# A change to a kernel

A Trainium2 kernel in raw Bass. Each change is traced through the code before it is run; then its result is given, and at the end why.

## The inputs

From the reference program:

~~~python
kernel_name = 'mk_conv_preact_d2_conv_nhwc128_1a83eb'
~~~

The reference program's inputs, by name, type and shape:

~~~text
x: float32 [4, 32, 128, 128]
L0_conv_norm1_w: float32 [1]
L0_conv_norm1_b: float32 [1]
L0_conv_Kcw: float32 [1, 32, 32, 17, 2]
L0_conv_Ksw: float32 [32, 1]
L0_conv_Qcw: float32 [1, 32, 32, 17, 2]
L0_conv_Qsw: float32 [32, 1]
L0_conv_Vcw: float32 [1, 32, 32, 17, 2]
L0_conv_Vsw: float32 [32, 1]
L0_conv_Pcw: float32 [32, 1, 64, 33, 2]
L0_conv_Psw: float32 [1, 32]
L0_conv_attn_w: float32 [1]
L0_conv_attn_b: float32 [1]
L0_conv_norm2_w: float32 [1]
L0_conv_norm2_b: float32 [1]
L0_conv_m0cw: float32 [1, 1, 64, 33, 2]
L0_conv_m0sw: float32 [1, 1]
L0_conv_m1cw: float32 [1, 1, 64, 33, 2]
L0_conv_m1sw: float32 [1, 1]
L0_conv_mon_w: float32 [1]
L0_conv_mon_b: float32 [1]
L1_conv_weight_real: float32 [32, 32, 128, 65]
L1_conv_weight_imag: float32 [32, 32, 128, 65]
~~~

## The kernel

This version passes the check below. Parts that the changes do not touch are left out, as marked.

~~~python
import math
import numpy as np
import concourse.bass as bass
from concourse import mybir
from contextlib import ExitStack
F32 = mybir.dt.float32
ALU = mybir.AluOpType
ACT = mybir.ActivationFunctionType
AX = mybir.AxisListType
NB, NT, NHD = 4, 32, 32
HH = WW = 128
NI = NB * NT
NG = 32
KW, KH = 33, 64
M2 = KW * KH
KP = 64 + KW
ROOT2 = math.sqrt(2.0)
COLS = ((0, 8), (8, 16), (16, 24), (24, KW))
ROWS = ((1, 2), (3, 4), (5, 6), (7, 8), (0,))
RW, RH = 17, 32
NUN = 3 * RW + 1
NCH = NUN // 4
GI = 8
NGRP = NI // GI
GPB = NT // GI
EPS = 1e-5
KWF = WW // 2 + 1
CB = 2
NBLK = (KW + 1) // CB
MB = CB * KH
PB = 4
NCK = NHD // PB
SL = 2
NCHK = HH // 2 // SL
SM = SL * KWF
NP = HH // 2
SCALARS = ["norm1_w", "norm1_b", "attn_w", "attn_b", "norm2_w", "norm2_b", "m0sw", "m1sw", "mon_w", "mon_b"]
def constants():
    c = {}
    n = np.arange(128)
    k = np.concatenate([np.arange(32), np.arange(-32, 0)])
    j = np.arange(KW)
    ph = 2 * np.pi * np.outer(n, k) / 128
    c["fh"] = np.concatenate([np.cos(ph), -np.sin(ph)], 1) / 128
# ... lines 45 to 50 stand in the diff
    c["cw"][0:KW], c["cw"][64:KP] = wt * np.cos(th).T, -wt * np.sin(th).T
    c["ident"] = np.eye(128)
    head = np.arange(NHD)
    c["selk"] = (head[:, None, None] == (4 * np.arange(NCK)[:, None] + np.arange(128)[None, :] % 4)[None]).reshape(NHD, -1) * 1.0
    c["ones"] = np.ones((128, 128))
    b = np.arange(128) // 32
    c["bmean"] = (b[:, None] == b[None, :]) / 32.0
    c["sel"] = (np.arange(128)[:, None] == 32 * np.arange(4)[None, :]) * 1.0
    c["gmean"] = (n[:, None] // 4 == n[None, :] // 4) / 4.0
    def sym(rows_in, rows_out):
        m = np.zeros((2, len(rows_in), 2, len(rows_out)))
        for a, ki in enumerate(rows_in):
            for o, ko in enumerate(rows_out):
                for s in (0, 1):
                    if ki == ko:
                        m[s, a, s, o] += 0.5
                    if ki == -ko:
                        m[s, a, s, o] += 0.5 if s == 0 else -0.5
        return m.reshape(2 * len(rows_in), 2 * len(rows_out))
    c["sym"] = sym(k, k)
    kr = np.concatenate([np.arange(16), np.arange(-16, 0)])
    c["symv"] = sym(kr, k)
    c["symr"] = sym(kr, kr)
    cm = np.zeros((NUN, RH))
    for f in range(3):
        cm[f * RW:f * RW + RW] = 64 * 2.0
        cm[f * RW] = 64 * np.where(kr == -16, 2.0, 1.0)
    cm = cm.reshape(NCH, 128).T
    c["cm"] = cm
    wg = np.zeros((128, KW))
    inside = (k >= -16) & (k < 16)
    for kw in range(KW):
        if kw == 0:
            w = np.where(np.abs(k) <= 16, 0.0, 1.0)
            wg[:, 0] = np.concatenate([w, np.where(k == -32, 0.0, w)])
        elif kw < 32:
            w = np.where(inside, 0.0, 2.0) if kw < RW else np.full(64, 2.0)
            wg[:, kw] = np.concatenate([w, w])
    c["wg"] = 64 * wg
    s = sym(k, k)
    r = list(k).index(-32)
    s[:, r] = 0
    s[:, 64 + r] = 0
    s[r, r] = 1
    c["ny"] = 64 * (s @ s.T)
    ka, kb = np.arange(65), np.arange(1, 64)
    c["qh"] = np.concatenate([np.cos(2 * np.pi * np.outer(n, ka) / 128), np.sin(2 * np.pi * np.outer(n, kb) / 128)], 1) / 128
    kf = np.arange(KWF)
    tf = 2 * np.pi * np.outer(n, kf) / 128
    cc, ss = np.cos(tf) / 128, np.sin(tf) / 128
    c["wide"] = np.concatenate([ss, cc, -ss, -cc], 1)
    th1 = 2 * np.pi * np.outer(np.arange(1, 65), n) / 128
    even, odd = np.cos(th1), -np.sin(th1)
    flip = (-1.0) ** n
    even[62], odd[62] = (1 + flip) / 2, (1 - flip) / 2
    t63 = 2 * np.pi * 63 * n / 128
    even[63], odd[63] = np.cos(t63), -np.sin(t63)
    c["eo"] = np.concatenate([even, odd], 0)
    cf = np.zeros((4, 32, 128))
    for f in range(4):
        for m in range(16):
            kw = 4 * m + f
            wf = 1.0 if kw == 0 else 2.0
            cf[f, m] = wf * np.cos(2 * np.pi * kw * n / 128)
            cf[f, 16 + m] = -wf * np.sin(2 * np.pi * kw * n / 128)
    cf[0, 16] = np.cos(np.pi * n)
    c["cf"] = cf.reshape(128, 128)
    return {k2: np.ascontiguousarray(v, dtype=np.float32) for k2, v in c.items()}
def bc(ap, dim, n):
    v = ap.unsqueeze(dim)
    shape = list(v.shape)
    shape[dim] = n
    return v.broadcast_to(shape)
class Chain:
    def __init__(self, eng, sem):
        self.eng, self.sem, self.n = eng, sem, 0
    def link(self, ins):
        self.n += 1
        ins.then_inc(self.sem, 1)
        self.eng.wait_ge(self.sem, self.n)
# ... lines 131 to 146 left out
def wait(eng, sem, value):
    if not (isinstance(value, int) and value <= 0):
        eng.wait_ge(sem, value)
# ... lines 150 to 156 left out
def build(nc, a, c, out):
# ... lines 158 to 162 left out
    xs = dram("xs", (NI, 2 * KW, KH))
# ... lines 164 to 170 left out
    ys = dram("ys", (NI, 2 * KW, KH))
# ... lines 172 to 177 left out
    def sem(name):
        assert name not in names
        names.add(name)
        h = nc.alloc_semaphore(name=name)
        if name not in POOL_TRANSFERS:
            held.append(h)
        return h
    with top:
        def keep(name, shape):
            return top.enter_context(nc.sbuf_tensor(name, shape, F32))
        fh = keep("fh", [128, 128])
        fw1 = keep("fw1", [128, 2 * KW])
        fw2 = keep("fw2", [128, 2 * KW])
# ... lines 191 to 199 left out
        kept = [("fh", fh), ("fw1", fw1), ("fw2", fw2), ("eh", eh), ("cw", cw), ("ident", ident),
                ("ones", ones), ("bmean", bmean), ("sel", sel), ("sym", sym)]
        scalar = {n: sc[:, i:i + 1] for i, n in enumerate(SCALARS)}
        vnames = {}
        mt = keep("mt", [128, NI])
        pa = keep("pa", [128, KW, 2, KH])
# ... lines 206 to 209 left out
        yall = keep("yall", [128, NI, WW])
        xa = yall[:, :, :].rearrange("p i w -> p (i w)")
# ... lines 212 to 221 left out
        wvn = att.enter_context(nc.sbuf_tensor("wvn", [2 * NHD, 3, KW, KH], F32))
        with ExitStack() as p1:
            def sb(name, shape):
                return p1.enter_context(nc.sbuf_tensor(name, shape, F32))
# ... lines 226 to 228 left out
            yb = sb("yb", [128, 2, 2, GI, KH])
            xst = sb("xst", [2 * KW, 2, GI, KH])
# ... lines 231 to 237 left out
            praw = room[0:NHD, 0:2 * M2].rearrange("n (h k z) -> n h k z", h=KH, k=KW)
# ... lines 239 to 251 left out
            symv = sb("symv", [2 * RH, 2 * KH])
# ... lines 253 to 255 left out
            f2 = [pb(f"f2_{i}", [2 * KW, GI * KH]) for i in range(2)]
            pg = pb("pg", [128, 512])
            pw = pb("pw", [128, 512])
# ... lines 259 to 262 left out
            s_e1 = sem("h_transform_copied")
            s_f2 = sem("w_transform_done")
            s_e2 = sem("w_transform_copied")
# ... lines 266 to 287 left out
            def _(sp):
# ... lines 289 to 300 left out
                full, rest = (NBLK - 1) * MB, KH
                sp.dma_start(wvn[NHD:2 * NHD].rearrange("n r w h -> n (r w h)"), wvn[0:NHD].rearrange("n r w h -> n (r w h)")).then_inc(s_wv, 16)
                for n, k in enumerate(POOL_K):
# ... lines 304 to 310 left out
            def _(pool):
                def store(b):
                    for u in range(GPB):
                        g = GPB * b + u
                        pool.wait_ge(s_e2, g + 1)
# ... lines 316 to 318 left out
                for q in s_xs:
                    pool.wait_ge(q, 16 * NGRP // 2)
            @block.scalar
            def _(act):
                for n, t in kept:
                    act.dma_start(t[:, :], c[n]).then_inc(s_const, 16)
                for i, n in enumerate(SCALARS):
# ... lines 326 to 329 left out
                for i, n in enumerate(("Ksw", "Qsw", "Vsw", "Psw")):
# ... lines 331 to 333 left out
                for i, n in enumerate(("Kcw", "Qcw", "Vcw")):
                    act.dma_start(kvq[:, i, :], a["L0_conv_" + n].rearrange("a n h w r -> (a n) (h w r)")).then_inc(s_w, 16)
                for i, n in enumerate(("m0cw", "m1cw")):
# ... lines 337 to 342 left out
                def copy_w(b, u):
                    g = GPB * b + u
                    act.wait_ge(s_f2, g + 1)
                    wait(act, s_xs[u % 2], 16 * nth(b, u))
                    act.activation(xst[:, u % 2], f2[u % 2][:, :].rearrange("m (i k) -> m i k", i=GI),
                                   ACT.Copy).then_inc(s_e2, 1)
                def copy(b):
                    for u in range(GPB):
                        g = GPB * b + u
                        act.wait_ge(s_f1, g + 1)
                        wait(act, s_f2, g - 1)
                        act.activation(yb[:, u % 2], f1[u % 2][:, :].rearrange("w (i r k) -> w r i k", i=GI, r=2),
                                       ACT.Copy, scale=rt[:, 0, b:b + 1]).then_inc(s_dc, 1)
                        act.wait_ge(s_dc, g + 1)
                        act.activation(yb[:, u % 2, 0, :, 0:1], yb[:, u % 2, 0, :, 0:1],
                                       ACT.Identity, bias=rt[:, 1, b:b + 1]).then_inc(s_e1, 1)
# ... lines 359 to 366 left out
            def _(pe):
# ... lines 368 to 377 left out
                for i in range(2):
                    for r in range(2):
                        o = 64 * (2 * i + r)
                        m = nc.tensor.matmul(pw[64:64 + KW, o:o + 64], mst[:, i, :, r], ident[64:128, 64:128], start=True, stop=True)
# ... lines 382 to 384 left out
                for i in range(3):
                    m = nc.tensor.transpose(pw[0:2 * RH, 32 * i:32 * i + 32],
# ... lines 387 to 389 left out
                nc.tensor.matmul(pw[0:NHD, 128:192], colt[:, 0, :], symr[:, :], start=True, stop=True)
                nc.tensor.matmul(pw[0:NHD, 192:256], colt[:, 1, :], symr[:, :], start=True, stop=True)
                nc.tensor.matmul(pw[0:NHD, 256:384], colt[:, 2, :], symv[:, :], start=True, stop=True).then_inc(s_sy, 1)
                def w_transform(b, u):
                    g = GPB * b + u
                    pe.wait_ge(s_e1, g + 1)
                    wait(pe, s_e2, g - 1)
                    for r, f in enumerate((fw1, fw2)):
# ... lines 398 to 400 left out
                    m.then_inc(s_f2, 1)
                def transform(b):
                    for u in range(GPB):
                        g = GPB * b + u
                        pe.wait_ge(s_xd[u], 16 * (b + 1))
                        wait(pe, s_e1, g - 1)
                        for i in range(GI):
                            m = nc.tensor.matmul(f1[u % 2][:, 128 * i:128 * i + 128],
                                                 xd[:, u, WW * i:WW * i + WW], fh[:, :], start=True, stop=True)
# ... lines 410 to 422 left out
            def _(dve):
# ... lines 424 to 440 left out
                ch.link(V.tensor_tensor(gs[:, 2, :], gs[:, 1, :], gs[:, 2, :], ALU.subtract))
# ... lines 442 to 454 left out
                V.tensor_copy(mtr, pw[64:64 + KW, 0:256].rearrange("w (m r h) -> w m r h", m=2, r=2)).then_inc(s_mtr, 1)
                dve.wait_ge(s_ct, 1)
                V.tensor_copy(colt[:, :, :], pw[0:2 * RH, 0:96].rearrange("m (i n) -> m i n", i=3)).then_inc(s_cts, 1)
# ... lines 458 to 461 left out
                ch.link(V.tensor_scalar(tmpg[:, 0, :], tmpg[:, 0, :], v1("mean"), None, ALU.subtract))
# ... lines 463 to 472 left out
                ch.link(V.tensor_tensor(v1("beta"), scalar["norm1_b"], v1("beta"), ALU.subtract))
# ... lines 474 to 483 left out
                for i in range(2):
                    s = V.tensor_copy(kq[:, i, :, 0, :], pw[0:NHD, 128 + 64 * i:192 + 64 * i].rearrange("n (r h) -> n r h", r=2))
                ch.link(V.tensor_copy(vf[:, :, 0, :], pw[0:NHD, 256:384].rearrange("n (r h) -> n r h", r=2)))
                for i in range(2):
                    ch.link(V.tensor_scalar(kq[:, i, 0], kq[:, i, 0], hs[:, i:i + 1], None, ALU.add))
                K, Q = kq[:, 0], kq[:, 1]
                ch.link(V.memset(gg[:, 3 * RW:NUN], 0.0))
                t0, t1 = kvq[:, 0, 0:RW * RH].rearrange("n (w h) -> n w h", w=RW), kvq[:, 1, 0:RW * RH].rearrange("n (w h) -> n w h", w=RW)
                ch.link(V.tensor_tensor(t0, Q[:, 0], K[:, 0], ALU.mult))
                ch.link(V.tensor_tensor(t1, Q[:, 1], K[:, 1], ALU.mult))
                gr = gg[:, 0:RW]
                ch.link(V.tensor_tensor(gr, t0, t1, ALU.add))
                ch.link(V.tensor_tensor(t0, Q[:, 1], K[:, 0], ALU.mult))
                ch.link(V.tensor_tensor(t1, Q[:, 0], K[:, 1], ALU.mult))
                ch.link(V.tensor_tensor(t0, t0, t1, ALU.subtract))
                V.tensor_tensor(gg[:, RW:2 * RW], gr, t0, ALU.subtract)
# ... lines 500 to 506 left out
                ch.link(V.tensor_tensor(wt[:, 0], wt[:, 0], pr[:, 1], ALU.subtract))
# ... lines 508 to 511 left out
                V.tensor_tensor(wvn[0:NHD, 1], wt[:, 1], wvn[0:NHD, 0], ALU.subtract)
# ... lines 513 to 524 left out
        with ExitStack() as p2:
            def sb(name, shape):
                return p2.enter_context(nc.sbuf_tensor(name, shape, F32))
# ... lines 528 to 545 left out
            tp = [pb(f"tp{i}", [128, 512]) for i in range(2)]
# ... lines 547 to 557 left out
            xsum = sb("xsum", [128, KW, KH])
# ... lines 559 to 585 left out
            def _(sp):
# ... lines 587 to 591 left out
                main = xns[0:(NBLK - 1) * NI * 3 * MB].rearrange("(q i r v h) -> i r v q h", q=NBLK - 1, r=3, v=CB, h=KH)
                tail = xns[(NBLK - 1) * NI * 3 * MB:].rearrange("(i r h) -> i r h", r=3, h=KH)
# ... lines 594 to 608 left out
            def _(act):
                act.wait_ge(s_xt, 16)
                act.activation(xt[:, RW:KW], xt[:, RW:KW], ACT.Copy, scale=v1("alpha")).then_inc(s_xh, 1)
                act.wait_ge(s_fac, 1)
                act.activation(xr[:, 1, 0:RW], xr[:, 0, 0:RW], ACT.Copy)
                act.activation(xr[:, 1, RW:2 * RW], xr[:, 0, 2 * RW:3 * RW], ACT.Copy, scale=-1.0)
                act.activation(xr[:, 1, 2 * RW:3 * RW], xr[:, 0, RW:2 * RW], ACT.Copy, scale=-1.0).then_inc(s_fac2, 1)
                def region(k):
                    for v in range(2):
                        i = 2 * k + v
                        act.wait_ge(s_r, i + 1)
                        act.activation(xrm[:, v, k, :], tp[v][:, 0:NI], ACT.Copy).then_inc(s_rc, 1)
                def gram_copies(kw):
                    act.wait_ge(s_t, kw + 1)
                    wait(act, s_gr, kw - 1)
                    act.activation(xg[:, kw % 2, 0, :], tg[kw % 2][:, 0:NI], ACT.Copy).then_inc(s_tc, 1)
                    if kw < KW - 1:
                        act.activation(xg[:, kw % 2, 1, :], tg[kw % 2][:, 0:NI], ACT.Copy, scale=wg[:, kw:kw + 1]).then_inc(s_tw, 1)
                    else:
                        act.wait_ge(s_ny, 1)
                        act.activation(xg[:, kw % 2, 1, :], pny[:, 0:NI], ACT.Copy).then_inc(s_tw, 1)
# ... lines 630 to 640 left out
            def _(pe):
                def region(k):
                    for v in range(2):
                        wait(pe, s_rc, 2 * k + v - 1)
                        nc.tensor.transpose(tp[v][:, 0:NI], xr[:, v, 4 * k:4 * k + 4].rearrange("p c h -> p (c h)"), ident[:, :]).then_inc(s_r, 1)
# ... lines 646 to 684 left out
                nc.tensor.transpose(tp[0][:, 0:NI], ad[:, :], ident[:, :]).then_inc(s_at, 1)
                pe.wait_ge(s_atc, 1)
                nc.tensor.matmul(tp[1][:, 0:1], at[:, :], v1("beta"), start=True, stop=True).then_inc(s_cb, 1)
            @block.vector
            def _(dve):
# ... lines 690 to 716 left out
                V.tensor_tensor(sco[:, :, :], sco[:, :, :], bc(mx[:, :], 2, NT), ALU.subtract).then_inc(s_mx, 1)
# ... lines 718 to 732 left out
                V.tensor_copy(at[:, :], tp[0][:, 0:NI]).then_inc(s_atc, 1)
# ... lines 734 to 736 left out
                ch.link(V.tensor_copy(v1("cbeta"), tp[1][:, 0:1]))
# ... lines 738 to 752 left out
        with ExitStack() as p3:
            def sb(name, shape):
                return p3.enter_context(nc.sbuf_tensor(name, shape, F32))
# ... lines 756 to 765 left out
            pw = [pb(f"pw{i}", [128, 512]) for i in range(4)]
# ... lines 767 to 780 left out
            def width(blk):
                return MB if blk < NBLK - 1 else KH
# ... lines 783 to 816 left out
            def _(act):
                for blk in range(NBLK):
# ... lines 819 to 823 left out
                    act.activation(a0[:, u, 0:m], acc[u][:, 0:m], ACT.Copy).then_inc(s_a0, 1)
# ... lines 825 to 827 left out
            def _(pe):
                def spread(t):
# ... lines 830 to 832 left out
                    nc.tensor.matmul(pw[t % 4][:, 0:3 * m].rearrange("p (r m) -> p r m", r=3), selk[g, k, :],
                                     wvn[g, :, CB * blk:CB * blk + m // KH, :].rearrange("n r w h -> n r (w h)"), start=True, stop=True).then_inc(s_w3, 1)
# ... lines 835 to 861 left out
            def _(dve):
                V = nc.vector
                def combine(blk):
                    u, m = blk % 2, width(blk)
                    dve.wait_ge(s_a0, blk + 1)
                    first = a0[:, u, 0:m].rearrange("p (w h) -> p w h", h=KH)
                    up, down = (acc[u][:, r * m:r * m + m].rearrange("p (w h) -> p w h", h=KH) for r in (1, 2))
                    dst = pa[:, CB * blk:CB * blk + m // KH]
                    V.tensor_tensor(dst[:, :, 1], up, first, ALU.add)
                    V.tensor_tensor(dst[:, :, 0], first, down, ALU.subtract).then_inc(s_ac, 1)
                for blk in range(NBLK):
                    u, m = blk % 2, width(blk)
                    for n in range(ND):
# ... lines 875 to 878 left out
                        V.tensor_tensor(q1[:, t % 2, :, :, 0:m], bc(pw[t % 4][:, 0:3 * m].rearrange("p (r m) -> p r m", r=3), 2, NB), spectra(blk), ALU.mult).then_inc(s_q, 1)
# ... lines 880 to 888 left out
        def product(ch, V, dst, src, t, lo, hi):
# ... lines 890 to 895 left out
            V.tensor_tensor(dst[:, lo:hi, 0], dst[:, lo:hi, 0], ti, ALU.subtract)
            last = V.tensor_tensor(dst[:, lo:hi, 1], dst[:, lo:hi, 1], tr, ALU.add)
# ... lines 898 to 907 left out
        with ExitStack() as p4:
            def sb(name, shape):
                return p4.enter_context(nc.sbuf_tensor(name, shape, F32))
            def pb(name, shape):
                return p4.enter_context(nc.psum_tensor(name, shape, F32))
            zp = sb("zp4", [128, KW, 2, KH])
            fs = sb("fs4", [128, KW, 2, KH])
            t4 = sb("t4", [128, 2, 2, 9, KH])
            ta = sb("t4a", [128, 2, 9 * 2 * KH])
            cs = sb("cs4", [128, 2, 128])
            m0c = sb("m0c4", [128, 2, KH])
# ... lines 919 to 931 left out
            after = {name: n + 1 for n, name in enumerate(ENERGY)}
# ... lines 933 to 944 left out
            def _(pe):
# ... lines 946 to 965 left out
                for q, chunks in enumerate(ROWS):
# ... lines 967 to 983 left out
            def _(act):
# ... lines 985 to 1007 left out
                A.activation(cs[:, 0], psy[:, 0:128], ACT.Copy).then_inc(s_cs, 1)
# ... lines 1009 to 1025 left out
                A.activation(cs[:, 1], psy[:, 256:384], ACT.Copy).then_inc(s_cs, 1)
# ... lines 1027 to 1036 left out
                for chunks in ROWS:
                    for j in chunks:
                        lo, hi = kw_of(j)
                        act.wait_ge(s_tr, n + 1)
                        A.activation(tt[:, lo:hi], ps[n % 3][:, 0:128 * (hi - lo)].rearrange("p (j i) -> p j i", i=NI), ACT.Copy).then_inc(s_trc, 1)
# ... lines 1042 to 1045 left out
            def _(dve):
# ... lines 1047 to 1052 left out
                def residual(j):
# ... lines 1054 to 1056 left out
                    V.tensor_tensor(fs[:, first:hi], pmx[j % 3][:, 128 * (first - lo):128 * (hi - lo)].rearrange("p (w r h) -> p w r h", r=2, h=KH), pa[:, first:hi], ALU.add).then_inc(s_fs, 1)
                e1, e2, ez, t, r = v1("e1"), v1("e2"), v1("ez"), v1("t"), v1("r")
                for g, (lo, hi) in enumerate(COLS):
# ... lines 1060 to 1068 left out
                    if g == 0:
                        dve.wait_ge(s_m0, 16)
                    product(ch, V, zp, fs, t4[:, g % 2], lo, hi).then_inc(s_z, 1)
                    if g == 0:
                        ch.link(V.reduce_sum(v1("mixsq"), ssq[:, :], axis=AX.X))
                        ch.link(V.tensor_scalar(v1("mixsq"), v1("mixsq"), 1.0 / (HH * WW), None, ALU.mult))
                        ch.link(V.tensor_copy(v1("mu"), fs[DC]))
                        mulv(ch, V, t, v1("mu"), v1("mu"))
                        ch.link(V.tensor_tensor(v1("mixsq"), v1("mixsq"), t, ALU.subtract))
                dve.wait_ge(s_en, after["m8"])
                ch.link(V.reduce_sum(e1, en[:, 0:11], axis=AX.X))
                ch.link(V.tensor_tensor(e1, v1("mixsq"), e1, ALU.subtract))
                dve.wait_ge(s_en, after["f3"])
                ch.link(V.reduce_sum(e2, en[:, 11:17], axis=AX.X))
                var, g_, kg, size = v1("var"), v1("g"), v1("kg"), v1("size")
                ch.link(V.tensor_tensor(var, e2, e1, ALU.add))
                root.rsqrt(dve, ch, V, r, var)
                mulv(ch, V, g_, r, scalar["attn_w"])
                mulv(ch, V, t, g_, g_)
                mulv(ch, V, t, t, var)
                root.rsqrt(dve, ch, V, r, t)
                mulv(ch, V, v1("kappa"), r, scalar["norm2_w"])
                mulv(ch, V, kg, v1("kappa"), g_)
                dve.wait_ge(s_en, after["z3"])
                ch.link(V.reduce_sum(ez, en[:, 17:23], axis=AX.X))
                mulv(ch, V, t, kg, kg)
                mulv(ch, V, t, t, ez)
                root.root(dve, V, size, t)
                mulv(ch, V, v1("q"), size, scalar["m0sw"])
                def rows_ready(q):
                    lo, hi = kw_of(ROWS[q][0])[0], kw_of(ROWS[q][-1])[1]
                    V.scalar_tensor_tensor(zp[:, lo:hi], pa[:, lo:hi], v1("q"), zp[:, lo:hi], ALU.mult, ALU.add).then_inc(s_zp, 1)
                rows_ready(0)
                ch.link(V.reciprocal(r, size))
                mulv(ch, V, r, r, kg)
                V.tensor_scalar(dg[:, 0, :], ident[:, :], r, None, ALU.mult).then_inc(s_dg, 1)
                rows_ready(1)
                rows_ready(2)
                rows_ready(3)
                rows_ready(4)
                mulv(ch, V, v1("skg"), kg, scalar["m0sw"])
                mulv(ch, V, t, v1("skg"), v1("mu"))
                mulv(ch, V, e1, scalar["m0sw"], scalar["norm2_b"])
                V.tensor_tensor(dcm[:, 0:1], e1, t, ALU.subtract).then_inc(s_dc, 1)
                V.tensor_scalar(dg[:, 1, :], ident[:, :], v1("skg"), None, ALU.mult).then_inc(s_dg, 1)
                V.tensor_scalar(dg[:, 2, :], ident[:, :], g_, None, ALU.mult).then_inc(s_dg, 1)
                dve.wait_ge(s_bc, 1)
                for i, dst in enumerate((c1b, c2b)):
                    ch.link(V.tensor_copy(dst[:, :], pbc[:, 128 * i:128 * i + 128]))
        for h in dead:
            held.remove(h)
            nc.release_semaphore(h)
        def lagged(b, u, k, body, *args):
            if k > u:
                if not (isinstance(b, int) and b == 0):
                    body(b - 1, u - k + GPB, *args)
            else:
                body(b, u - k, *args)
        def inverse_h(pe, b, u, ts, pz, s_ts, s_s1, s_z):
            g = GPB * b + u
            pe.wait_ge(s_ts, g + 1)
            wait(pe, s_z, g)
            for i in range(GI):
                for v in range(2):
                    m = nc.tensor.matmul(pz[64 * v:64 * v + KW, 128 * i:128 * i + 128], ts[:, u % 2, :, i], eh[:, 128 * v:128 * v + 128], start=True, stop=True)
            m.then_inc(s_s1, 1)
        def inverse_w(pe, b, u, zs, pi, s_z, s_s2, s_add):
            g = GPB * b + u
            pe.wait_ge(s_z, g + 1)
            wait(pe, s_add, g)
            for i in range(GI):
                m = nc.tensor.matmul(pi[:, 128 * i:128 * i + 128], zs[0:KP, u % 2, i, :], cw[:, :], start=True, stop=True)
            m.then_inc(s_s2, 1)
        with ExitStack() as p5:
            def sb(name, shape):
                return p5.enter_context(nc.sbuf_tensor(name, shape, F32))
            def pb(name, shape):
                return p5.enter_context(nc.psum_tensor(name, shape, F32))
            mg = sb("mg5", [128, GPB, GI, WW])
            ts = sb("ts5", [128, 2, KW, GI])
# ... lines 1149 to 1155 stand in the diff
            pi = pb("pi5", [128, GI * 128])
            pf = pb("pf5", [128, GI * 128])
            pw = pb("pw5", [2 * KW, GI * KH])
            pq = pb("pq5", [128, 512])
            s_mg = sems("p5_mixed_loaded", GPB)
# ... lines 1161 to 1173 stand in the diff
                        wait(sp, s_m5, g + 1 - GPB)
                        sp.dma_start(mg[:, u], mixr[:, bass.ds(g * GI, GI), :]).then_inc(s_mg[u], 16)
                each_batch(load)
                sp.dma_start(room[:, 2 * M2:4 * M2], bass.AP(mpl.tensor, 2 * M2, [[0, 128], [1, 2 * M2]])).then_inc(s_m1, 16)
            @block.gpsimd
            def _(pool):
                def stage(b, u):
                    g = GPB * b + u
                    wait(pool, s_s1, g - 1)
                    nc.gpsimd.tensor_copy(ts[:, u % 2], tt[:, :, bass.ds(g * GI, GI)]).then_inc(s_ts, 1)
                def store(b, u):
                    g = GPB * b + u
                    pool.wait_ge(s_e2, g + 1)
                    pool.dma_start(ys[bass.ds(g * GI, GI)].rearrange("i m k -> m i k"), yo[:, u]).then_inc(s_yo[u], 16)
                def body(b):
                    for u in range(GPB):
                        lagged(b, u, 0, stage)
                        lagged(b, u, 2, store)
                each_batch(body)
                store(NB - 1, GPB - 2)
                store(NB - 1, GPB - 1)
                for q in s_yo:
                    pool.wait_ge(q, 16 * NGRP // GPB)
            @block.tensor
            def _(pe):
                def forward_h(b, u):
                    g = GPB * b + u
# ... lines 1201 to 1215 stand in the diff
                        lagged(b, u, 1, forward_h)
# ... lines 1217 to 1226 stand in the diff
                def rows_back(b, u):
                    g = GPB * b + u
                    act.wait_ge(s_s1, g + 1)
                    wait(act, s_s2, g - 1)
                    act.activation(zs[0:KP, u % 2], pz[0:KP, :].rearrange("m (i h) -> m i h", i=GI), ACT.Copy).then_inc(s_z, 1)
                def forward_copy(b, u):
# ... lines 1233 to 1239 stand in the diff
                    act.activation(yall[:, g * GI:g * GI + GI, :], pre[:, u % 2], ACT.Gelu).then_inc(s_y, 1)
                    act.wait_ge(s_y, g + 1)
                    wait(act, s_rd, g - 1)
                    act.activation(sq[:, u % 2], yall[:, g * GI:g * GI + GI, :], ACT.Square).then_inc(s_sqd, 1)
                def body(b):
                    for u in range(GPB):
# ... lines 1246 to 1253 stand in the diff
                V.memset(pz[32:64, :], 0.0).then_inc(s_pz, 1)
                def scale(b, u):
                    g = GPB * b + u
                    dve.wait_ge(s_mg[u], 16 * (b + 1))
                    wait(dve, s_y, g - 1)
                    V.tensor_tensor(pre[:, u % 2], mg[:, u], bc(c1b[:, bass.ds(g * GI, GI)], 2, WW), ALU.mult).then_inc(s_m5, 1)
                def add(b, u):
                    g = GPB * b + u
                    dve.wait_ge(s_s2, g + 1)
                    dve.wait_ge(s_m5, g + 1)
                    V.tensor_tensor(pre[:, u % 2], pre[:, u % 2], pi[:, :].rearrange("h (i w) -> h i w", i=GI), ALU.add).then_inc(s_add, 1)
                def sum_squares(b, u):
                    g = GPB * b + u
                    dve.wait_ge(s_sqd, g + 1)
                    V.reduce_sum(ysq[:, bass.ds(g * GI, GI)], sq[:, u % 2], axis=AX.X).then_inc(s_rd, 1)
                def copy_out(b, u):
# ... lines 1270 to 1276 stand in the diff
                        lagged(b, u, 1, sum_squares)
                        lagged(b, u, 0, add)
                        lagged(b, u, 1, copy_out)
                each_batch(body)
                sum_squares(NB - 1, GPB - 1)
                copy_out(NB - 1, GPB - 1)
                dve.wait_ge(s_q5, 1)
                ch = Chain(dve, s_v5)
                ch.link(V.tensor_scalar(v1("ysq"), pq[:, 0:1], 1.0 / (HH * WW), None, ALU.mult))
        with ExitStack() as p6:
            def sb(name, shape):
                return p6.enter_context(nc.sbuf_tensor(name, shape, F32))
            def pb(name, shape):
                return p6.enter_context(nc.psum_tensor(name, shape, F32))
            yt = sb("yt6", [128, KW, 2, KH])
            zp = sb("zp6", [128, KW, 2, KH])
            t6 = sb("t6", [128, 2, 2, 9, KH])
            tx = sb("t6x", [128, 2, 9, 2, KH])
            ta = sb("t6a", [128, 2, 9 * 2 * KH])
            cs = sb("cs6", [128, 128])
            en = sb("en6", [128, 8])
            cr = sb("cr6", [128, 8])
            dg = sb("dg6", [128, NI])
            ps = [pb(f"ptr6_{i}", [128, 512]) for i in range(4)]
            psy = pb("psy6", [128, 512])
            pbc = pb("pbc6", [128, 512])
            s_ld = sems("hidden_columns_loaded", len(COLS))
            s_z, s_en = sem("p6_products_ready"), sem("p6_energy_sums_done")
            s_sa, s_cs, s_sc = sem("p6_column0_transposed"), sem("p6_column0_copied"), sem("p6_column0_symmetrised")
            s_pg, s_zp = sem("attention_spectrum_scaled"), sem("p6_spectrum_ready")
            s_tr, s_trc, s_v6 = sem("p6_rows_transposed"), sem("p6_rows_copied"), sem("p6_vector_steps")
            s_dg, s_bc = sem("p6_factors_ready"), sem("p6_factors_spread")
            root = Root(sem("p6_root_asked"), sem("p6_root_given"))
            block = p6.enter_context(nc.Block())
            NC6 = len(ROWS) * 2 - 1
            @block.sync
            def _(sp):
                for g, (lo, hi) in enumerate(COLS):
                    sp.dma_start(yt[:, lo:hi].rearrange("p w r h -> p (w r h)"), ys[:, 2 * lo:2 * hi, :].rearrange("i m k -> i (m k)")).then_inc(s_ld[g], 16)
            @block.tensor
            def _(pe):
                pe.wait_ge(s_z, 1)
                nc.tensor.transpose(psy[:, 0:128], zp[:, 0].rearrange("p r h -> p (r h)"), ident[:, :]).then_inc(s_sa, 1)
                pe.wait_ge(s_cs, 1)
                nc.tensor.matmul(psy[:, 128:256], cs[:, :], sym[:, :], start=True, stop=True).then_inc(s_sc, 1)
                n = 0
                for q, chunks in enumerate(ROWS):
                    pe.wait_ge(s_zp, q + 1)
                    for j in chunks:
                        lo, hi = kw_of(j)
                        wait(pe, s_trc, n - 3)
                        for kw in range(lo, hi):
                            m = nc.tensor.transpose(ps[n % 4][:, 128 * (kw - lo):128 * (kw - lo) + 128], zp[:, kw].rearrange("p r h -> p (r h)"), ident[:, :])
                        m.then_inc(s_tr, 1)
                        n += 1
                pe.wait_ge(s_dg, 1)
                nc.tensor.matmul(pbc[:, 0:128], ones[:, :], dg[:, :], start=True, stop=True).then_inc(s_bc, 1)
            @block.scalar
            def _(act):
                A = nc.scalar
                def squares(n, src, col, scale=1.0):
                    size = math.prod(src.shape[1:])
                    square_sum(act, s_en, n, ta[:, n % 2, 0:size], src, en[:, col:col + 1], scale)
                def product_energy(g, n):
                    lo, hi = max(COLS[g][0], 1), COLS[g][1]
                    act.wait_ge(s_z, g + 1)
                    squares(n, zp[:, lo:hi].rearrange("p w r h -> p (w r h)"), g, ROOT2)
                A.activation(v1("warm6"), ident[:, 0:1], ACT.Sqrt)
                A.activation(pa[:, :, :, :], pa[:, :, :, :], ACT.Copy, scale=v1("g")).then_inc(s_pg, 1)
                product_energy(0, 1)
                act.wait_ge(s_sa, 1)
                A.activation(cs[:, :], psy[:, 0:128], ACT.Copy).then_inc(s_cs, 1)
                act.wait_ge(s_sc, 1)
                squares(2, psy[:, 128:256], 4)
                squares(3, psy[:, 128:256].rearrange("p (r h) -> p r h", r=2)[:, :, 32], 5)
                for g in range(1, len(COLS)):
                    product_energy(g, g + 3)
                root.serve(act, A, v1("r"))
                root.serve(act, A, v1("t"))
                n = 0
                for chunks in ROWS:
                    for j in chunks:
                        lo, hi = kw_of(j)
                        act.wait_ge(s_tr, n + 1)
                        A.activation(tt[:, lo:hi], ps[n % 4][:, 0:128 * (hi - lo)].rearrange("p (j i) -> p j i", i=NI), ACT.Copy).then_inc(s_trc, 1)
# ... lines 1362 to 1364 left out
            def _(dve):
# ... lines 1366 to 1370 left out
                for g, (lo, hi) in enumerate(COLS):
# ... lines 1372 to 1374 left out
                    if g == 0:
                        ch.link(V.tensor_copy(yb_, yt[DC]))
                        mulv(ch, V, t, yb_, yb_)
                        ch.link(V.tensor_tensor(t, v1("ysq"), t, ALU.subtract))
# ... lines 1379 to 1382 left out
                        ch.link(V.tensor_tensor(mean, mean, t, ALU.subtract))
# ... lines 1384 to 1410 left out
                ch.link(V.tensor_tensor(mean, mean, t, ALU.subtract))
# ... lines 1412 to 1418 left out
        en8 = fwd.enter_context(nc.sbuf_tensor("en8", [128, 2, NGRP], F32))
        spare = pa[:, :, :, :].rearrange("p w r h -> p (w r h)")[:, 0:4 * GI * WW]
        with ExitStack() as p7:
            def sb(name, shape):
                return p7.enter_context(nc.sbuf_tensor(name, shape, F32))
# ... lines 1424 to 1430 left out
            pi = pb("pi7", [128, GI * 128])
            pf = pb("pf7", [128, GI * 128])
# ... lines 1433 to 1438 left out
            s_f1, s_e1, s_sq7 = sem("p7_h_transform_done"), sem("p7_h_transform_copied"), sem("p7_squares_summed")
# ... lines 1440 to 1456 left out
            def _(pe):
                pe.wait_ge(s_qh, 16)
                pe.wait_ge(s_pz, 1)
                def forward_h(b, u):
                    g = GPB * b + u
                    pe.wait_ge(s_add, g + 1)
                    wait(pe, s_e1, g)
                    for i in range(GI):
                        m = nc.tensor.matmul(pf[:, 128 * i:128 * i + 128], yall[:, g * GI + i, :], qh[:, :], start=True, stop=True)
                    m.then_inc(s_f1, 1)
                def body(b):
                    for u in range(GPB):
                        lagged(b, u, 0, lambda c_, v: inverse_h(pe, c_, v, ts, pz, s_ts, s_s1, s_z))
                        lagged(b, u, 1, forward_h)
                        lagged(b, u, 0, lambda c_, v: inverse_w(pe, c_, v, zs, pi, s_z, s_s2, s_add))
# ... lines 1472 to 1474 left out
            def _(act):
                def stage(b, u):
                    g = GPB * b + u
                    wait(act, s_s1, g - 1)
                    act.activation(ts[:, u % 2], tt[:, :, bass.ds(g * GI, GI)], ACT.Copy).then_inc(s_ts, 1)
                def rows_back(b, u):
# ... lines 1481 to 1483 left out
                    act.activation(zs[0:KP, u % 2], pz[0:KP, :].rearrange("m (i h) -> m i h", i=GI), ACT.Copy).then_inc(s_z, 1)
                def forward_copy(b, u):
                    g = GPB * b + u
                    act.wait_ge(s_f1, g + 1)
                    v = pf[:, :].rearrange("w (i k) -> w i k", i=GI)
                    act.activation(y1[:, bass.ds(g * GI, GI), 0:65], v[:, :, 0:65], ACT.Copy)
                    act.activation(y1[:, bass.ds(g * GI, GI), 66:129], v[:, :, 65:128], ACT.Copy).then_inc(s_e1, 1)
                    act.wait_ge(s_e1, g + 1)
# ... lines 1492 to 1494 left out
                def body(b):
                    for u in range(GPB):
                        lagged(b, u, 1, rows_back)
                        lagged(b, u, 0, stage)
                        lagged(b, u, 2, forward_copy)
# ... lines 1500 to 1503 left out
                act.wait_ge(s_sq7, NGRP)
            @block.vector
            def _(dve):
# ... lines 1507 to 1509 left out
                def hidden(b, u):
                    g = GPB * b + u
                    y = yall[:, g * GI:g * GI + GI, :]
# ... lines 1513 to 1524 left out
                    V.tensor_tensor(y, y, pi[:, :].rearrange("h (i w) -> h i w", i=GI), ALU.add).then_inc(s_add, 1)
# ... lines 1526 to 1529 left out
        with ExitStack() as p8:
            def sb(name, shape):
                return p8.enter_context(nc.sbuf_tensor(name, shape, F32))
# ... lines 1533 to 1569 left out
            yb = yall[:, :, :].rearrange("h (b o) w -> h b o w", b=NB)
            def load_weights(eng, p, c_):
# ... lines 1572 to 1578 left out
                for r, w in enumerate((a["L1_conv_weight_real"], a["L1_conv_weight_imag"])):
# ... lines 1580 to 1587 left out
            def _(sp):
# ... lines 1589 to 1606 left out
                def body(b):
                    for u in range(GPB):
                        lagged(b, u, 0, load)
                        lagged(b, u, 3, store)
# ... lines 1611 to 1613 left out
                sp.wait_ge(s_st, 16 * NB * NGRP)
# ... lines 1615 to 1648 left out
            def _(pe):
# ... lines 1650 to 1702 left out
                def body(b):
                    for u in range(GPB):
                        lagged(b, u, 0, rows_back)
                        lagged(b, u, 1, pixels)
# ... lines 1707 to 1718 left out
            def _(act):
# ... lines 1720 to 1723 left out
                def rows(c_):
                    act.wait_ge(s_sp, c_ + 1)
                    wait(act, s_ms, c_ - 1)
                    for half in range(2):
                        src, re, im = spectrum_rows(c_, 0, half)
                        for b in range(2):
                            act.activation(re[:, b].rearrange("i q c w -> i q (c w)"), src[:, b].rearrange("i q c w -> i q (c w)"), ACT.Copy)
                        act.activation(im[:, :, :, 0], src[:, :, :, 1], ACT.Copy)
                        m = act.activation(im[:, :, :, 1], src[:, :, :, 0], ACT.Copy, scale=-1.0)
# ... lines 1733 to 1735 left out
                for c_ in range(NCHK):
# ... lines 1737 to 1740 left out
                    act.activation(neg[:, c_ % 2].rearrange("p q b c w -> p q (b c) w"), mixed(c_)[:, :, 1].rearrange("p q b c w -> p q (b c) w"), ACT.Copy).then_inc(s_nc, 1)
                    if c_ + 2 < NCHK:
                        rows(c_ + 2)
                def rows_copy(b, u):
# ... lines 1745 to 1747 left out
                    act.activation(zz[:, u % 2], px[u % 2][:, :].rearrange("k (j e) -> k j e", j=GI), ACT.Copy).then_inc(s_hc, 1)
# ... lines 1749 to 1753 left out
            def _(dve):
# ... lines 1755 to 1763 left out
                ch.link(V.tensor_tensor(mo[:, 1, :], mo[:, 1, :], en2[:, :, 0], ALU.subtract))
# ... lines 1765 to 1771 left out
                ch.link(V.tensor_tensor(gs[:, 2, :], gs[:, 1, :], gs[:, 2, :], ALU.subtract))
# ... lines 1773 to 1776 left out
                V.tensor_tensor(y0, y0, bc(gs[:, 0, :], 2, NT), ALU.subtract).then_inc(s_b0, 1)
# ... lines 1778 to 1789 left out
                def pairs(c_):
# ... lines 1791 to 1795 left out
                    for q in range(SL):
                        P, N = v[:, q, 0], neg[:, u, q if last else 1 - q]
                        E, O = (osl[:, u, e, q].rearrange("p b (c w) -> p b c w", c=2) for e in range(2))
                        flat_in = [t[:, :, :, 0:16].rearrange("p b c w -> p (b c) w") for t in (P, N)]
                        flat_out = [t.rearrange("p b c w -> p (b c) w") for t in (E, O)]
                        m = V.tensor_tensor(flat_out[0], flat_in[0], flat_in[1], ALU.add)
                        if last and q == 0:
                            m = V.tensor_tensor(flat_out[1], flat_in[0], flat_in[1], ALU.subtract)
                        else:
                            V.tensor_tensor(O[:, :, 0], P[:, :, 1, 0:16], N[:, :, 1, 0:16], ALU.subtract)
                            m = V.tensor_tensor(O[:, :, 1], N[:, :, 0, 0:16], P[:, :, 0, 0:16], ALU.subtract)
                    pt8.link(m)
                    for q in range(SL):
                        P, N = v[0:32, q, 0], neg[0:32, u, q if last else 1 - q]
                        V.tensor_tensor(osl[0:32, u, 0, q, :, 16], P[:, :, 0, 16], N[:, :, 0, 16], ALU.add)
                        c = 0 if last and q == 0 else 1
                        m = V.tensor_tensor(osl[0:32, u, 1, q, :, 16], P[:, :, c, 16], N[:, :, c, 16], ALU.subtract)
# ... lines 1813 to 1849 left out
~~~

## The check

Each version is built for the chip and then run in the instruction-level simulator with its race detector on. The run must end, and the outputs must be finite and agree with the reference within bounds. A version can fail by a data race, a semaphore race, a deadlock, NaN or inf, wrong values, a read of memory that it has not written, or a refusal by the build. The simulator fills memory that was never written with NaN and refuses most reads of bytes that still belong to an earlier tile.

## Change 1, to the kernel above

~~~diff
--- before.py
+++ after.py
@@ -45,6 +45,9 @@
     th = 2 * np.pi * np.outer(n, j) / 128
     c["fw1"] = np.stack([np.cos(th), -np.sin(th)], 2).reshape(128, -1) / 128
     c["fw2"] = np.stack([np.sin(th), np.cos(th)], 2).reshape(128, -1) / 128
+    kp = np.arange(33)
+    tp = 2 * np.pi * np.outer(n, kp) / 128
+    c["ph"] = np.concatenate([np.cos(tp), -np.sin(tp[:, 1:])], 1) / 128
     c["eh"] = np.concatenate([np.concatenate([np.cos(ph).T, -np.sin(ph).T], 0), np.concatenate([np.sin(ph).T, np.cos(ph).T], 0)], 1)
     wt = np.where(j == 0, 1.0, 2.0)[:, None]
     c["cw"] = np.zeros((KP, 128))
@@ -1149,7 +1152,10 @@
             zs = sb("zs5", [128, 2, GI, 128])
             pre = sb("pre5", [128, 2, GI, WW])
             sq = sb("sq5", [128, 2, GI, WW])
-            yf = sb("yf5", [128, 2, 2, GI, KH])
+            even = sb("even5", [128, 2, GI, 33])
+            odd = sb("odd5", [128, 2, GI, 32])
+            sines = sb("sines5", [2 * KW, 2, GI, 32])
+            ph = sb("ph5", [128, 65])
             yo = sb("yo5", [2 * KW, GPB, GI, KH])
             ysq = sb("ysq5", [128, NI])
             pz = pb("pz5", [128, GI * 128])
@@ -1161,13 +1167,16 @@
             s_ts, s_s1, s_z, s_s2 = sem("p5_spectra_staged"), sem("p5_rows_done"), sem("p5_rows_copied_back"), sem("p5_pixels_done")
             s_m5 = sem("p5_mixed_scaled")
             s_add, s_y, s_sqd, s_rd = sem("p5_preactivation_ready"), sem("hidden_ready"), sem("hidden_squared"), sem("hidden_squares_summed")
+            s_f3 = sem("p5_w_transform_sines_done")
             s_f1, s_e1, s_f2, s_e2, s_yo = sem("p5_h_transform_done"), sem("p5_h_transform_copied"), sem("p5_w_transform_done"), sem("p5_w_transform_copied"), sems("hidden_spectrum_stored", GPB)
             s_q5, s_v5 = sem("hidden_energy_done"), sem("p5_vector_steps")
             s_pz, s_m1 = sem("p5_gap_cleared"), sem("m1_weights_loaded")
+            s_ph, s_sn = sem("p5_matrix_loaded"), sem("p5_sine_part_copied")
             block = p5.enter_context(nc.Block())
             mixr = mixd.rearrange("i h w -> h i w")
             @block.sync
             def _(sp):
+                sp.dma_start(ph[:, :], c["ph"]).then_inc(s_ph, 16)
                 def load(b):
                     for u in range(GPB):
                         g = GPB * b + u
@@ -1201,15 +1210,14 @@
                     pe.wait_ge(s_y, g + 1)
                     wait(pe, s_e1, g)
                     for i in range(GI):
-                        m = nc.tensor.matmul(pf[:, 128 * i:128 * i + 128], yall[:, g * GI + i, :], fh[:, :], start=True, stop=True)
+                        m = nc.tensor.matmul(pf[:, 128 * i:128 * i + 65], yall[:, g * GI + i, :], ph[:, :], start=True, stop=True)
                     m.then_inc(s_f1, 1)
                 def forward_w(b, u):
                     g = GPB * b + u
                     pe.wait_ge(s_e1, g + 1)
                     wait(pe, s_e2, g)
-                    for r, f in enumerate((fw1, fw2)):
-                        m = nc.tensor.matmul(pw[:, :], f[:, :], yf[:, u % 2, r].rearrange("w i k -> w (i k)"), start=(r == 0), stop=(r == 1))
-                    m.then_inc(s_f2, 1)
+                    nc.tensor.matmul(pq[0:2 * KW, 0:32 * GI], fw2[:, :], odd[:, u % 2].rearrange("w i k -> w (i k)"), start=True, stop=True).then_inc(s_f3, 1)
+                    nc.tensor.matmul(pw[:, 0:33 * GI], fw1[:, :], even[:, u % 2].rearrange("w i k -> w (i k)"), start=True, stop=True).then_inc(s_f2, 1)
                 def body(b):
                     for u in range(GPB):
                         lagged(b, u, 0, lambda c_, v: inverse_h(pe, c_, v, ts, pz, s_ts, s_s1, s_z))
@@ -1217,10 +1225,12 @@
                         lagged(b, u, 0, lambda c_, v: inverse_w(pe, c_, v, zs, pi, s_z, s_s2, s_add))
                         lagged(b, u, 1, forward_w)
                 pe.wait_ge(s_pz, 1)
+                pe.wait_ge(s_ph, 16)
                 each_batch(body)
                 forward_h(NB - 1, GPB - 1)
                 forward_w(NB - 1, GPB - 1)
                 pe.wait_ge(s_rd, NGRP)
+                pe.wait_ge(s_sn, NGRP)
                 nc.tensor.matmul(pq[:, 0:1], ysq[:, :], ones[:, 0:1], start=True, stop=True).then_inc(s_q5, 1)
             @block.scalar
             def _(act):
@@ -1233,7 +1243,14 @@
                     g = GPB * b + u
                     act.wait_ge(s_f1, g + 1)
                     wait(act, s_f2, g - 1)
-                    act.activation(yf[:, u % 2], pf[:, :].rearrange("w (i r k) -> w r i k", i=GI, r=2), ACT.Copy).then_inc(s_e1, 1)
+                    v = pf[:, :].rearrange("w (i k) -> w i k", i=GI)
+                    act.activation(even[:, u % 2], v[:, :, 0:33], ACT.Copy)
+                    act.activation(odd[:, u % 2], v[:, :, 33:65], ACT.Copy).then_inc(s_e1, 1)
+                def sines_copy(b, u):
+                    g = GPB * b + u
+                    act.wait_ge(s_f3, g + 1)
+                    wait(act, s_e2, g - 1)
+                    act.activation(sines[:, u % 2], pq[0:2 * KW, 0:32 * GI].rearrange("m (i k) -> m i k", i=GI), ACT.Copy).then_inc(s_sn, 1)
                 def gelu(b, u):
                     g = GPB * b + u
                     act.wait_ge(s_add, g + 1)
@@ -1246,8 +1263,10 @@
                         lagged(b, u, 0, rows_back)
                         lagged(b, u, 1, forward_copy)
                         lagged(b, u, 0, gelu)
+                        lagged(b, u, 1, sines_copy)
                 each_batch(body)
                 forward_copy(NB - 1, GPB - 1)
+                sines_copy(NB - 1, GPB - 1)
             @block.vector
             def _(dve):
                 V = nc.vector
@@ -1270,7 +1289,11 @@
                     g = GPB * b + u
                     dve.wait_ge(s_f2, g + 1)
                     wait(dve, s_yo[u], 16 * b)
-                    V.tensor_copy(yo[:, u], pw[:, :].rearrange("m (i k) -> m i k", i=GI)).then_inc(s_e2, 1)
+                    dve.wait_ge(s_sn, g + 1)
+                    P, Q = pw[:, 0:33 * GI].rearrange("m (i k) -> m i k", i=GI), sines[:, u % 2]
+                    V.tensor_copy(yo[:, u, :, 0:1], P[:, :, 0:1])
+                    V.tensor_tensor(yo[:, u, :, 1:32], P[:, :, 1:32], Q[:, :, 0:31], ALU.add)
+                    V.tensor_tensor(yo[:, u, :, 63:31:-1], P[:, :, 1:33], Q, ALU.subtract).then_inc(s_e2, 1)
                 def body(b):
                     for u in range(GPB):
                         lagged(b, u, 0, scale)
~~~

### Trace

1. The diff, hunk by hunk.
 - `constants()`: adds `kp`, `tp` and `c["ph"]`.
 - Phase 5 buffers: `yf` goes; `even`, `odd`, `sines`, `ph` arrive.
 - Semaphores: `s_f3`, `s_ph`, `s_sn`. A DMA on `sp` loads `ph`.
 - PE: `forward_h` writes 65 columns per image of `pf`. `forward_w` becomes two independent matmuls, into `pq[0:66, 0:256]` and `pw[:, 0:264]`. Waits on `s_ph` and `s_sn` are added.
 - ACT: `forward_copy` splits in two. `sines_copy` is new, called in the body at lag 1 and once at the tail.
 - DVE: `copy_out` waits on `s_sn` and writes `yo` with three instructions.

2. Constants. The next line, `c["eh"]`, still uses `ph`, the array built from `k`; the new lines bind only `kp` and `tp`, so it is untouched. `np.cos(tp)` is 128x33 and `-np.sin(tp[:, 1:])` is 128x32, together 128x65, which matches `sb("ph5", [128, 65])`. The handling of `c` in `build` is left out; existing entries are reached as `c[n]` in the same way.

3. Algebra. Before, column k was fw1ᵀ·C(k) + fw2ᵀ·S(k), where C uses cos/128 and S uses -sin/128. C is even in k and S is odd, so column -k is P(k) - Q(k).
 - The old order is index 0..31 for k = 0..31 and index 32..63 for k = -32..-1.
 - P has k = 0..32. Q has k = 1..32 at index k-1.
 - Index 0 takes P(0), since S(0) = 0.
 - Indices 1..31 take P[1:32] + Q[0:31], k = 1..31, 31 wide on both sides.
 - `63:31:-1` names 63, 62, ..., 32, that is k = -1, ..., -32, and takes P[1:33] - Q[0:32]. The first is P(1)-Q(1) at 63, the last P(32)-Q(32) at 32.
 All 64 places are written once, with the right sign and the same 1/128 factors.

4. Is the reversed write legal? The operand has step -1 in its last dimension, partitions 0..65 in dim 0, fp32, and a start that is a whole element. The Trainium skill's VectorE page names step ±1 among the packed-mode conditions, so a negative element step exists for the engine. How the builder parses such a slice is not printed. Nothing visible refuses it. This stays a small residual risk.

5. Space. `yf` took 2·2·8·64·4 = 8192 bytes per partition. The new buffers take 2112 + 2048 + 2048 + 260 = 6468. The total shrinks. PSUM is unchanged: `pz`, `pi`, `pf` two banks each, `pw` and `pq` one each, eight in all. Outputs of 264 and 256 fp32 fit one bank. In `pf` the slice 128i..128i+64 stays in one bank, because four images fill a bank.

6. Unwritten reads. `v[:, :, 0:33]` and `v[:, :, 33:65]` cover exactly the 65 columns written; 65..127 go unread. `pw` is read to 264 and `pq` to 256, both fully written. `ph` is loaded by `sp` with +16, and PE waits `s_ph` at 16 before `each_batch`. No read meets fresh memory.

7. Does splitting `forward_copy` leave `even` unfinished at `s_e1`? Only the second activation increments. The Trainium skill's PSUM page gives ScalarE as a strict FIFO, and engine-attached updates fire on completion, so `even` is complete when `odd` is. For reuse, group g writes slot g%2 after `s_f2 >= g-1`, which is forward_w(g-2). Its `odd` matmul precedes its `even` matmul, and the TensorE page states matmuls complete in program order. At g = 2 the wait is 1, set by group 0. At g = 31 it is 30, set by group 29. Since GPB is 4, u%2 equals g%2.

8. Can PE overwrite `pq` while ACT reads it? forward_w(g) waits `s_e2 >= g`, with no direct wait on `s_sn`. `s_e2 = g` comes from copy_out(g-1), which waited `s_sn >= g`, which is sines_copy(g-1). For g = 1: `s_e2 = 1` implies `s_sn >= 1`. For g = 17 it implies 17, for g = 31 it implies 31. The order is transitive and holds. The same wait protects `pw`, whose three DVE readers end with the one that increments. While ACT reads `pq`, PE writes `pw`, `pz`, `pf` or `pi`, all other banks, so no bank collision follows.

9. `sines` reuse: sines_copy(g) waits `s_e2 >= g-1`, so copy_out(g-2) has read the slot. For g = 0 and 1 the value is at most 0 and `wait` emits nothing, rightly. `copy_out` waits `s_sn >= g+1` before reading Q. `yo[:, u]` is written only after the `s_yo[u]` wait, which stands above all three writes. The pool store waits `s_e2 >= g+1`.

10. Is there a cycle? One trip g:
 - PE: inverse_h(g), forward_h(g-1), inverse_w(g), forward_w(g-1).
 - ACT: rows_back(g), forward_copy(g-1), gelu(g), sines_copy(g-1).
 - DVE: scale(g), sum_squares(g-1), add(g), copy_out(g-1).
 gelu(g) needs add(g), which precedes the blocked copy_out(g-1). Its `s_rd >= g-1` is sum_squares(g-2), an earlier trip. sines_copy(g-1) needs forward_w(g-1), whose waits are forward_copy(g-1), ahead of it on ACT, and copy_out(g-2), from the previous trip. Its own `s_e2 >= g-2` is copy_out(g-3). No edge points forward.
 For g = 0 the lagged calls are skipped. For b = 1, u = 0 they run group 3.

11. Tail. ACT runs forward_copy(31) and sines_copy(31), which waits `s_e2 >= 30`. DVE runs sum_squares(31) and copy_out(31). PE waits `s_rd >= 32` and `s_sn >= 32`, so the write to `pq[:, 0:1]` follows the last ACT read of that bank. `s_sn` gets 31 increments in the body and one at the tail, exactly 32.

12. DVE operands: each `tensor_tensor` takes P from PSUM and Q from SBUF, one PSUM input. Output, P and Q all start at partition 0. Legal.

13. Semaphores: three more, each with one incrementing engine, all monotone. The full count is not printed.

14. Forecast: the values, ordering and space all hold. The riskiest new access is the rewrite of `pq` by forward_w, closed by `dve.wait_ge(s_sn, g + 1)` ahead of the `s_e2` increment that PE waits for. The reversed slice is the only leftover doubt. A pass is expected.

Verdict before the run: it passes the check (chance of passing: 85 in 100).

### Result

The version passed the check. It also gave the right result on a Trainium2 chip.

## Why change 1 passed

A near version failed with a data race:

~~~text
PsumBankConflict: PSUM bank conflict (core 0): Activation READ(pq5) and the earlier PE WRITE(pq5) both use PSUM bank 7, partitions 0-31, and nothing orders them: the earlier instruction is PE instruction #1648 and engine Activation is only synchronized with PE instructions through #1646.
Prior Instruction I-4522 :  PE Matmult wait:S[hidden_squares_summed]>=16 out=[dt.float32@pq5_set:[[512, 128], [1, 1]]] in=[dt.float32@ones_set:[[128, 128], [1, 1]], dt.float32@ysq5_set:[[128, 128], [1, 128]]] start_tensor_calc=True stop_tensor_calc=True tile_size=(128, 128) tile_position=(0, 0)  update:S[hidden_energy_done]++1
[cut]
~~~

From that version to this one:

~~~diff
--- before.py
+++ after.py
@@ -1231,4 +1231,5 @@
                 forward_w(NB - 1, GPB - 1)
                 pe.wait_ge(s_rd, NGRP)
+                pe.wait_ge(s_sn, NGRP)
                 nc.tensor.matmul(pq[:, 0:1], ysq[:, :], ones[:, 0:1], start=True, stop=True).then_inc(s_q5, 1)
             @block.scalar
~~~

Rule, from the message and the Trainium skill's PSUM page: two engines must not use one PSUM bank in the same partitions unless something orders them, even at different columns.

Before the change, phase 5 used `pq` only for the final energy matmul and DVE's read of it, so `pe.wait_ge(s_rd, NGRP)` was enough. Now `forward_w` also writes `pq` and ACT's `sines_copy` reads it.

`NGRP` is 128 / 8 = 16. `s_rd` at 16 shows that `sum_squares` of group 15 is done. In the DVE tail that precedes `copy_out`, so it does not show that `sines_copy(NB - 1, GPB - 1)` has read `pq`. `pe.wait_ge(s_sn, NGRP)` adds that: ACT increments `s_sn` 15 times in the body and once in the tail.

The near version lacks only this line. Its message names the PE matmul #1648 on `pq5` with wait `hidden_squares_summed>=16`, against an Activation READ of `pq5`, bank 7. The reader is synchronized only through PE #1646. That reader is likely the last `sines_copy`, whose `s_f3` wait covers the sine matmul.

Inside the loop the chain closes otherwise: `copy_out` waits for `s_sn`, then increments `s_e2`, which the next `forward_w` awaits. This version also gave the right result on the chip; the near version's behaviour there is not run.

The trace in hindsight. The forecast was right. Step 11 decided it: the final `pq[:, 0:1]` write follows the last ACT read because of the `s_sn` wait. Step 8 rightly closed the loop reuse.

Step 7 is false in "At g = 31 it is 30, set by group 29": the last group is 15, where the wait is 14, set by group 13. Step 8 is false in "For g = 17 it implies 17, for g = 31 it implies 31": neither group exists. Step 11 is false in "31 increments in the body and one at the tail, exactly 32", and in the groups numbered 31: they are 15, one and 16, with waits at 16 and `s_e2 >= 14`.

The result settles step 4's doubt over `63:31:-1` and step 13's unprinted semaphore count. Step 2 rested partly on left-out lines of `build`.

To carry over. When a change gives a PSUM bank a new reader on another engine, check every later write to that bank, the one-off write after the loop included. What orders it must cover that reader, directly or through a chain of waits as in the loop, not just the producer of its operands.
